# A change to a kernel

A Trainium2 kernel in Tile for eight cores. Each change is traced through the code before it is run; then its result is given, and at the end why.

## The inputs

From the reference program:

~~~python
kernel_name = 'mk_seq_postln_d1_jaxref_r8_0adee2'
~~~

The reference program's inputs, by name, type and shape, before any split over the cores:

~~~text
L0_attn_x: bfloat16 [4, 1024, 128]
L0_attn_Wq: bfloat16 [128, 128]
L0_attn_Wk: bfloat16 [128, 128]
L0_attn_Wv: bfloat16 [128, 128]
L0_attn_Wo: bfloat16 [128, 128]
L0_attn_Wg1: bfloat16 [128, 8]
L0_attn_Wg2: bfloat16 [8, 128]
L0_attn_ln_w: bfloat16 [128]
L0_attn_ln_b: bfloat16 [128]
L0_ffn_gate_w: bfloat16 [128, 8]
L0_ffn_Wg: bfloat16 [8, 128, 352]
L0_ffn_Wu: bfloat16 [8, 128, 352]
L0_ffn_Wd: bfloat16 [8, 352, 128]
L0_ffn_Sg: bfloat16 [128, 176]
L0_ffn_Su: bfloat16 [128, 176]
L0_ffn_Sd: bfloat16 [176, 128]
~~~

## The kernel

This version passes the check below.

~~~python
import numpy as np
import ml_dtypes
import concourse.bass as bass
import concourse.tile as tile
from concourse import mybir
from concourse.libnrt import (
    PhysicalAddress,
    get_dma_mask_from_physical,
    logical_to_physical_core_id,
)
BF = mybir.dt.bfloat16
FH = mybir.dt.float16
F32 = mybir.dt.float32
U32 = mybir.dt.uint32
ACT = mybir.ActivationFunctionType
ALU = mybir.AluOpType
EPS = 1e-5
NE = 8
NI = 352
NG = 2
TG = 256
NCH = 2
SC = 64.0
def input_shard_spec():
    return {"L0_attn_x": (("core_a", "core_b"), None, None)}
def _rope_tables():
    d = 8
    inv = 1.0 / 10000.0 ** (np.arange(0, d, 2, dtype=np.float32) / np.float32(d))
    pos = np.arange(1024, dtype=np.float32)
    ang = (pos[:, None] * inv[None, :].astype(np.float32)).astype(np.float32)
    cos = np.concatenate([np.cos(ang), np.cos(ang)], axis=-1)
    sin = np.concatenate([-np.sin(ang), np.sin(ang)], axis=-1)
    t = np.stack([cos, sin], axis=0).reshape(2, 2, 4, 128, 8) / 8.0
    own = t.transpose(1, 3, 0, 2, 4)
    pre = np.stack([np.zeros_like(own[0]), own[0]])
    t = np.stack([pre, own], axis=2).reshape(256, 128)
    return np.ascontiguousarray(t).astype(np.float16)
def _consts():
    ident = np.eye(128, dtype=np.float32)
    m = np.arange(128) % 64
    causal = (np.arange(64)[None, :] >= m[:, None]).astype(np.float32)
    p = np.arange(128)
    bd = (p[:, None] // 8 == p[None, :] // 8).astype(np.float32)
    cen = ident - 1.0 / 128
    return np.concatenate([ident, causal, bd, cen], axis=1).astype(np.float16)
def _identb():
    return np.eye(128, dtype=np.float32).astype(ml_dtypes.bfloat16)
def _consts32():
    p = np.arange(128)
    maskj = (((p[:, None] % 32) // 8) == np.arange(4)[None, :]).astype(np.float32)
    half = np.stack([(p < 64) * 0.5, (p >= 64) * 0.5], axis=1).astype(np.float32)
    iota8 = np.tile(np.arange(8, dtype=np.float32)[None, :], (128, 1))
    return np.concatenate([maskj, half, iota8], axis=1).astype(np.float32)
class _Ordered:
    def __init__(self, tc, engine):
        self._tc, self._engine = tc, engine
    def __getattr__(self, name):
        f = getattr(self._engine, name)
        if not callable(f):
            return f
        def call(*args, **kw):
            r = f(*args, **kw)
            if isinstance(r, bass.BassInstruction):
                self._tc.keep_in_program_order(r)
            return r
        return call
class _OrderedCore:
    def __init__(self, tc):
        self._nc = tc.nc
        for e in ("tensor", "vector", "scalar", "gpsimd"):
            setattr(self, e, _Ordered(tc, getattr(tc.nc, e)))
    def __getattr__(self, name):
        return getattr(self._nc, name)
def kernel(tc, ins, outs):
    nc = _OrderedCore(tc)
    out = outs[0]
    x = ins["L0_attn_x"]
    Wq, Wk, Wv, Wo = (ins["L0_attn_" + n] for n in ("Wq", "Wk", "Wv", "Wo"))
    Wg1, Wg2 = ins["L0_attn_Wg1"], ins["L0_attn_Wg2"]
    ln_w, ln_b = ins["L0_attn_ln_w"], ins["L0_attn_ln_b"]
    gate_w = ins["L0_ffn_gate_w"]
    Wg, Wu, Wd = ins["L0_ffn_Wg"], ins["L0_ffn_Wu"], ins["L0_ffn_Wd"]
    Sg, Su, Sd = ins["L0_ffn_Sg"], ins["L0_ffn_Su"], ins["L0_ffn_Sd"]
    rope_d = nc.inline_tensor(_rope_tables(), name="rope_tab")
    const_d = nc.inline_tensor(_consts(), name="const_tab")
    identb_d = nc.inline_tensor(_identb(), name="identb_tab")
    const32_d = nc.inline_tensor(_consts32(), name="const32_tab")
    with (
        tc.sbuf_pool(name="w", bufs=1) as wp,
        tc.sbuf_pool(name="a", bufs=2) as ap,
        tc.sbuf_pool(name="h", bufs=4) as hp,
        tc.psum_pool(name="px", bufs=4) as px,
        tc.psum_pool(name="py", bufs=3) as py,
        tc.psum_pool(name="pd", bufs=1) as pd,
        tc.tile_pool(name="dr", bufs=1, space=bass.MemoryType.DRAM) as dr,
    ):
        pp_ = [px, py]
        cb_d = dr.tile([16, 128], FH, name="cb_d")
        x_all = wp.tile([128, 2, 4, 128], BF, name="x_all")
        rope = wp.tile([128, 2, 2, 4, 8], FH, name="rope")
        cst = wp.tile([128, 448], FH, name="cst")
        identb = wp.tile([128, 128], BF, name="identb")
        cst32 = wp.tile([128, 14], F32, name="cst32")
        wall = wp.tile([128, 384], BF, name="wall")
        w12 = wp.tile([128, 128], FH, name="w12")
        wo_sb = wp.tile([128, 128], BF, name="wo_sb")
        wg1_sb = wp.tile([128, 8], BF, name="wg1_sb")
        wg2_sb = wp.tile([8, 128], BF, name="wg2_sb")
        lnw_sb = wp.tile([128, 1], BF, name="lnw_sb")
        lnb_sb = wp.tile([128, 1], BF, name="lnb_sb")
        gw_sb = wp.tile([128, 8], BF, name="gw_sb")
        wg_sb = wp.tile([128, 24 * 128], BF, name="wg_sb")
        wu_sb = wp.tile([128, 24 * 128], BF, name="wu_sb")
        wd_sb = wp.tile([128, 24, 128], BF, name="wd_sb")
        recv = [wp.tile([64 if g else 128, 8, 256], BF, name=f"recv{g}") for g in range(3)]
        fz = wp.tile([128, 256], BF, name="fz")
        nc.vector.memset(fz[:], 0.0)
        warm = wp.tile([128, 1], F32, name="warm")
        nc.vector.memset(warm[:], 0.0)
        nfill = [0]
        def fill(n):
            nfill[0] += 1
            ft = pd.tile([128, 512], F32, name=f"fill{nfill[0]}", tag="d")
            for _ in range(n):
                nc.tensor.matmul(ft[:, 0:256], lhsT=fz[:, 0:128], rhs=fz[:, 0:256], start=True, stop=True)
        nc.vector.memset(recv[0][:], 0.0)
        nc.sync.dma_start(
            out=x_all[:], in_=x[0].rearrange("(h p c) e -> p h c e", h=2, c=4)
        )
        nc.scalar.dma_start(out=identb[:], in_=identb_d[:, :])
        nc.scalar.activation(warm[:], warm[:], ACT.Silu)
        nc.gpsimd.dma_start(out=wall[:, 0:128], in_=Wq[:, :])
        nc.sync.dma_start(out=wall[:, 128:256], in_=Wk[:, :])
        ppe = nc.tensor.partition_id()
        hpe = ppe % 2
        pid = nc.sync.partition_id()
        nc.scalar.dma_start(out=wall[:, 256:384], in_=Wv[:, :])
        nc.scalar.dma_start(out=cst[:], in_=const_d[:, :])
        nc.gpsimd.dma_start(out=wo_sb[:], in_=Wo[:, :])
        nc.sync.dma_start(
            out=rope[:].rearrange("p a b c e -> p (a b c e)"),
            in_=rope_d[bass.ds((pid % 2) * 128, 128), :],
        )
        nc.gpsimd.dma_start(out=lnw_sb[:], in_=ln_w[:].rearrange("(p o) -> p o", o=1))
        nc.sync.dma_start(out=cst32[:], in_=const32_d[:, :])
        nc.gpsimd.dma_start(out=wg1_sb[:], in_=Wg1[:, :])
        nc.sync.dma_start(out=wg2_sb[:], in_=Wg2[:, :])
        nc.sync.dma_start(out=lnb_sb[:], in_=ln_b[:].rearrange("(p o) -> p o", o=1))
        nc.sync.dma_start(out=gw_sb[:], in_=gate_w[:, :])
        nc.vector.memset(wg_sb[:, 176:256], 0.0)
        nc.vector.memset(wu_sb[:, 176:256], 0.0)
        nc.vector.memset(wd_sb[:, 1, :], 0.0)
        for j in (1, 2):
            nc.vector.memset(recv[j][:], 0.0)
        nc.sync.dma_start(out=wg_sb[:, 0:176], in_=Sg[:, :])
        nc.sync.dma_start(out=wu_sb[:, 0:176], in_=Su[:, :])
        nc.sync.dma_start(out=wd_sb[:, 0, :], in_=Sd[0:128, :])
        nc.sync.dma_start(out=wd_sb[0:48, 1, :], in_=Sd[128:176, :])
        wdf = Wd[:, :, :].rearrange("e i h -> (e i) h")
        for hlf in range(2):
            es = slice(4 * hlf, 4 * hlf + 4)
            cs = slice(256 + 1408 * hlf, 256 + 1408 * hlf + 1408)
            nc.sync.dma_start(
                out=wg_sb[:, cs].rearrange("p (e i) -> p e i", e=4),
                in_=Wg[es, :, :].rearrange("e p i -> p e i"),
            )
            nc.sync.dma_start(
                out=wu_sb[:, cs].rearrange("p (e i) -> p e i", e=4),
                in_=Wu[es, :, :].rearrange("e p i -> p e i"),
            )
            nc.sync.dma_start(
                out=wd_sb[:, 2 + 11 * hlf : 13 + 11 * hlf, :],
                in_=wdf[1408 * hlf : 1408 * hlf + 1408, :].rearrange("(k p) h -> p k h", p=128),
            )
        ident = cst[:, 0:128]
        causal = cst[:, 128:192]
        bdm = cst[:, 192:320]
        cen = cst[:, 320:448]
        maskj = cst32[:, 0:4]
        half5 = cst32[:, 4:6]
        iota8 = cst32[:, 6:14]
        eps3 = wp.tile([128, 1], F32, name="eps3")
        nc.gpsimd.memset(eps3[:], EPS)
        nhalf = wp.tile([128, 4], F32, name="nhalf")
        nc.gpsimd.memset(nhalf[:], -0.5)
        r1 = [wp.tile([128, NCH, 132], F32, name=f"r1{g}") for g in range(NG)]
        for g in range(NG):
            nc.gpsimd.memset(r1[g][:, :, 128:129], float(np.sqrt(128 * EPS)))
        lnw32 = wp.tile([128, 1], F32, name="lnw32")
        w1f = wp.tile([128, 128], F32, name="w1f")
        cen32 = wp.tile([128, 128], F32, name="cen32")
        nc.gpsimd.tensor_copy(lnw32[:], lnw_sb[:])
        nc.gpsimd.tensor_scalar(
            out=w1f[:], in0=wo_sb[:], scalar1=lnw32[:, 0:1], scalar2=None, op0=ALU.mult
        )
        nc.gpsimd.tensor_copy(cen32[:], cen)
        xflat = x_all[:].rearrange("p h c e -> p (h c e)")
        xTg = [wp.tile([128, TG], BF, name=f"xT{g}") for g in range(NG)]
        xpT = wp.tile([128, 512], BF, name="xpT")
        fill(6)
        x_ps = px.tile([128, 4, 128], BF, name="x_ps", tag="mm")
        for c in range(4):
            nc.tensor.transpose(x_ps[:, c, :], xflat[:, bass.ds(hpe * 512 + c * 128, 128)], identb[:])
        for g in range(NG):
            nc.vector.tensor_copy(
                xTg[g][:].rearrange("e (p c) -> e p c", c=4),
                x_ps[:, :, g * 64 : (g + 1) * 64].rearrange("e c p -> e p c"),
            )
        def prefix_x():
            xp_ps = py.tile([128, 4, 128], BF, name="xp_ps", tag="mm")
            for c in range(4):
                nc.tensor.transpose(xp_ps[:, c, :], x_all[:, 0, c, :], identb[:])
            nc.scalar.copy(
                xpT[:].rearrange("e (p c) -> e p c", c=4), xp_ps[:].rearrange("e c p -> e p c")
            )
        qk = [wp.tile([128, NCH, 2, 128], FH, name=f"qk{g}") for g in range(NG)]
        v2 = [wp.tile([128, NCH, 2, 128], FH, name=f"v2{g}") for g in range(NG)]
        gt = [wp.tile([128, NCH, 128], FH, name=f"gt{g}") for g in range(NG)]
        qkr = [wp.tile([128, NCH, 2, 128], FH, name=f"qkr{g}") for g in range(NG)]
        def proj(g):
            for c in range(NCH):
                if c:
                    yield
                pj = pp_[g].tile([128, 384], F32, name=f"pj{g}{c}", tag="mm")
                o = c * 128
                nc.tensor.matmul(pj[:], lhsT=xTg[g][:, o : o + 128], rhs=wall[:], start=True, stop=True)
                nc.scalar.activation(
                    qk[g][:, c].rearrange("p a e -> p (a e)"), pj[:, 0:256], ACT.Silu
                )
                pjs[g].append(pj)
        pjs = [[], []]
        def v2_act(g, cs):
            for c in cs:
                for c2 in range(2):
                    nc.scalar.activation(
                        v2[g][:, c, c2, :], pjs[g][c][:, 256:384], ACT.Copy, scale=half5[:, c2 : c2 + 1]
                    )
        def v2_dve(g):
            for c in range(NCH):
                if c:
                    yield
                nc.vector.tensor_tensor(
                    out=v2[g][:, c],
                    in0=pjs[g][c][:, 256:384].unsqueeze(1).broadcast_to([128, 2, 128]),
                    in1=half5.unsqueeze(2).broadcast_to([128, 2, 128]),
                    op=ALU.mult,
                )
        def rope_apply(eng, eng2, dst, src, which, cs, rep, nm, mid=False, eng0=None):
            nch = cs.stop - cs.start
            cosb = rope[:, which, 0, cs, :].unsqueeze(2).broadcast_to([128, nch, rep, 8])
            sinv = rope[:, which, 1, cs, :]
            ta = wp.tile([128, nch, rep, 8], FH, name="ta" + nm)
            tb = wp.tile([128, nch, rep, 8], FH, name="tb" + nm)
            s3 = src.rearrange("p c (h d) -> p c h d", d=8)
            (eng0 or eng).tensor_tensor(out=ta[:], in0=s3, in1=cosb, op=ALU.mult)
            for hh in range(2):
                if hh == 1 and mid:
                    yield
                eng.tensor_tensor(
                    out=tb[:, :, :, 4 * hh : 4 * hh + 4],
                    in0=s3[:, :, :, 4 - 4 * hh : 8 - 4 * hh],
                    in1=sinv[:, :, 4 * hh : 4 * hh + 4].unsqueeze(2).broadcast_to([128, nch, rep, 4]),
                    op=ALU.mult,
                )
            if eng2 is not eng:
                yield
            eng2.tensor_tensor(
                out=dst.rearrange("p c (h d) -> p c h d", d=8), in0=ta[:], in1=tb[:], op=ALU.add
            )
        kp = [wp.tile([128, 2, 128], FH, name=f"kp{hf}") for hf in range(2)]
        vp = wp.tile([128, 4, 128], FH, name="vp")
        kpr = [wp.tile([128, 2, 128], FH, name=f"kpr{hf}") for hf in range(2)]
        def prefix_proj():
            for hf in range(2):
                if hf:
                    yield
                pp = py.tile([128, 2, 256], F32, name=f"pp{hf}", tag="mm")
                cs = slice(2 * hf, 2 * hf + 2)
                for c in range(2):
                    o = (2 * hf + c) * 128
                    nc.tensor.matmul(
                        pp[:, c, :], lhsT=xpT[:, o : o + 128], rhs=wall[:, 128:384], start=True, stop=True
                    )
                nc.scalar.activation(kp[hf][:], pp[:, :, 0:128], ACT.Silu)
                pps.append(pp)
        pps = []
        def prefix_v():
            for hf in range(2):
                if hf:
                    yield
                nc.scalar.activation(
                    vp[:, 2 * hf : 2 * hf + 2, :], pps[hf][:, :, 128:256], ACT.Copy, scale=0.5
                )
        aT = wp.tile([128, 128], F32, name="aT")
        w2 = wp.tile([128, 128], FH, name="w2")
        xb = [wp.tile([128, NCH, 128], F32, name=f"xb{g}") for g in range(NG)]
        bcol = wp.tile([128, 128], FH, name="bcol")
        def prep_w12():
            w1t_ps = pd.tile([8, 128], BF, name="w1t_ps", tag="d")
            nc.tensor.transpose(w1t_ps[:], wg1_sb[:], identb[:])
            w1t = wp.tile([8, 128], BF, name="w1t")
            nc.scalar.copy(w1t[:], w1t_ps[:])
            yield
            w12_ps = pd.tile([128, 128], F32, name="w12_ps", tag="d")
            nc.tensor.matmul(w12_ps[:], lhsT=w1t[:], rhs=wg2_sb[:], start=True, stop=True)
            nc.scalar.copy(w12[:], w12_ps[:])
        def gates(g):
            g_ps = px.tile([128, NCH, 128], F32, name=f"g_ps{g}", tag="mm")
            for c in range(NCH):
                o = c * 128
                nc.tensor.matmul(
                    g_ps[:, c, :], lhsT=xTg[g][:, o : o + 128], rhs=w12[:], start=True, stop=True
                )
            nc.scalar.activation(gt[g][:], g_ps[:], ACT.Tanh, scale=0.5)
        def prep_wo():
            aT_ps = pd.tile([128, 128], F32, name="aT_ps", tag="d")
            nc.tensor.matmul(aT_ps[:], lhsT=w1f[:], rhs=cen32[:], start=True, stop=True)
            nc.scalar.copy(aT[:], aT_ps[:])
            yield
            b_ps = pd.tile([128, 1], F32, name="b_ps", tag="d")
            nc.tensor.matmul(b_ps[:], lhsT=wo_sb[:], rhs=lnb_sb[:], start=True, stop=True)
            nc.scalar.copy(bcol[:], b_ps[:, 0:1].broadcast_to([128, 128]))
        def prep_wo2():
            w2_ps = pd.tile([128, 128], F32, name="w2_ps", tag="d")
            nc.tensor.matmul(w2_ps[:], lhsT=aT[:], rhs=cen32[:], start=True, stop=True)
            nc.scalar.activation(w2[:], w2_ps[:], ACT.Copy, scale=SC)
        def prep_xb(g):
            xb_ps = py.tile([128, NCH, 128], F32, name=f"xb_ps{g}", tag="mm")
            for c in range(NCH):
                nc.tensor.matmul(
                    xb_ps[:, c, :], lhsT=xTg[g][:, c * 128 : (c + 1) * 128], rhs=cen,
                    start=(c == 0), stop=False,
                )
                nc.tensor.matmul(
                    xb_ps[:, c, :], lhsT=bcol[:], rhs=cen, start=False, stop=(c == NCH - 1)
                )
            nc.scalar.copy(xb[g][:], xb_ps[:])
        x2T = [wp.tile([128, TG], FH, name=f"x2T{g}") for g in range(NG)]
        cw = [wp.tile([128, 8, NCH], FH, name=f"cw{g}") for g in range(NG)]
        xc = [wp.tile([128, 4 if g else 8, TG], FH, name=f"xc{g}") for g in range(NG)]
        xh = [wp.tile([128, 4, 128], FH, name=f"xh{hv}") for hv in range(2)]
        s_sbs, s_bds = {}, {}
        def states(g):
            s_ps = px.tile([128, 4, 32], F32, name=f"s_ps{g}", tag="mm")
            terms = [(kpr[c // 2][:, c % 2], vp[:, c], 4) for c in range(4)]
            for gg in range(g):
                terms += [(qkr[gg][:, c, 1], v2[gg][:, c, c2], 4) for c in range(NCH) for c2 in range(2)]
            terms += [(qkr[g][:, i // 2, 1], v2[g][:, i // 2, i % 2], 3 - i) for i in range(3)]
            for i, (kk, vv, n) in enumerate(terms):
                if i == len(terms) - 3 and g:
                    yield
                for r in range(4):
                    rows = slice(32 * r, 32 * r + 32)
                    nc.tensor.matmul(
                        s_ps[rows, 4 - n :, :],
                        lhsT=kk[:, rows],
                        rhs=vv[:, rows].unsqueeze(1).broadcast_to([128, n, 32]),
                        start=(i == 0),
                        stop=(i == len(terms) - 1),
                    )
            s_sb = ap.tile([128, 4, 32], FH, name=f"s_sb{g}", tag="s_sb")
            nc.scalar.copy(s_sb[:], s_ps[:])
            s_sbs[g] = s_sb
        def masked_states(g):
            s_sb = s_sbs[g]
            s_bd = ap.tile([128, 4, 4, 32], FH, name=f"s_bd{g}", tag="s_bd")
            nc.vector.tensor_tensor(
                out=s_bd[:],
                in0=s_sb[:].unsqueeze(2).broadcast_to([128, 4, 4, 32]),
                in1=bdm.rearrange("p (r e) -> p r e", r=4).unsqueeze(1).broadcast_to([128, 4, 4, 32]),
                op=ALU.mult,
            )
            s_bds[g] = s_bd
        def attn_a(g):
            yield from rope_apply(
                nc.vector,
                nc.vector,
                qkr[g][:].rearrange("p c a e -> p c (a e)"),
                qk[g][:].rearrange("p c a e -> p c (a e)"),
                1,
                slice(2 * g, 2 * g + 2),
                32,
                f"o{g}",
                mid=(g == 1),
            )
            yield
            tq_ps = pp_[g].tile([128, NCH, 128], FH, name=f"tq_ps{g}", tag="mm")
            tk_ps = py.tile([128, NCH, 128], FH, name=f"tk_ps{g}", tag="mm")
            qT = ap.tile([128, TG], FH, name=f"qT{g}", tag="qT")
            kT = ap.tile([128, TG], FH, name=f"kT{g}", tag="kT")
            qbd = ap.tile([128, 4, TG], FH, name=f"qbd{g}", tag="qbd")
            for a, t_ps in ((0, tq_ps), (1, tk_ps)):
                for c in range(NCH):
                    nc.tensor.transpose(t_ps[:, c, :], qkr[g][:, c, a, :], ident)
            if g:
                nc.vector.tensor_copy(kT[:], tk_ps[:].rearrange("p c n -> p (c n)"))
            else:
                nc.scalar.copy(kT[:], tk_ps[:].rearrange("p c n -> p (c n)"))
            yield
            if g:
                nc.scalar.copy(qT[:], tq_ps[:].rearrange("p c n -> p (c n)"))
            for j in range(4):
                nc.vector.tensor_scalar(
                    out=qbd[:, j, :], in0=qT[:] if g else tq_ps[:].rearrange("p c n -> p (c n)"),
                    scalar1=maskj[:, j : j + 1], scalar2=None, op0=ALU.mult,
                )
            yield
            if g == 0:
                nc.scalar.copy(qT[:], tq_ps[:].rearrange("p c n -> p (c n)"))
                yield
            em = [ap.tile([128, NCH, 4, 64], FH, name=f"em{g}{r}", tag=f"em{r}") for r in range(4)]
            def energy(r):
                rows = slice(32 * r, 32 * r + 32)
                e_ps = pp_[g].tile([128, NCH, 4, 64], F32, name=f"e_ps{g}{r}", tag="mm")
                for c in range(NCH):
                    for c2 in range(2):
                        o = c * 128 + c2 * 64
                        nc.tensor.matmul(
                            e_ps[64 * c2 : 64 * c2 + 64, c, :, :],
                            lhsT=kT[rows, o : o + 64],
                            rhs=qbd[rows, :, o : o + 64],
                            start=True,
                            stop=True,
                        )
                cb = causal.unsqueeze(1).broadcast_to([128, 8, 64])
                src = e_ps[:].rearrange("p c j n -> p (c j) n")
                eng = nc.vector
                if g == 1 and r == 0:
                    et = ap.tile([128, 8, 64], FH, name=f"et{g}{r}", tag="et")
                    nc.scalar.copy(et[:], src)
                    src = et[:]
                    eng = nc.gpsimd
                eng.tensor_tensor(
                    out=em[r][:].rearrange("p c j n -> p (c j) n"), in0=src, in1=cb, op=ALU.mult
                )
            for r in (0, 1, 2) if g == 0 else (1, 2, 3, 0):
                energy(r)
                yield
            og = ap.tile([128, NCH, 128], FH, name=f"og{g}", tag="og")
            o_ps = pp_[g].tile([128, NCH, 128], F32, name=f"o_ps{g}", tag="mm")
            order = (0, 1, 2, 3) if g == 0 else (1, 2, 3, 0)
            for r in order:
                for h in range(4 * r, 4 * r + 4):
                    for c in range(NCH):
                        for c2 in range(2):
                            nc.tensor.matmul(
                                o_ps[64 * c2 : 64 * c2 + 64, c, 8 * h : 8 * h + 8],
                                lhsT=em[r][:, c, h % 4, :],
                                rhs=v2[g][:, c, c2, 8 * h : 8 * h + 8],
                                start=(h == 4 * order[0] and c == 0),
                                stop=False,
                            )
                yield
                if g == 0 and r == 0:
                    energy(3)
                    yield
            for c in range(NCH):
                for c2 in range(2):
                    o = c * 128 + c2 * 64
                    nc.tensor.matmul(
                        o_ps[64 * c2 : 64 * c2 + 64, c, :],
                        lhsT=qT[:, o : o + 64],
                        rhs=s_bds[g][:, 2 * c + c2].rearrange("p r e -> p (r e)"),
                        start=False,
                        stop=(c == NCH - 1),
                    )
            yield
            nc.vector.scalar_tensor_tensor(
                out=og[:], in0=gt[g][:], scalar=1.0, in1=o_ps[:], op0=ALU.add, op1=ALU.mult
            )
            ogT_ps = pp_[g].tile([128, NCH, 128], FH, name=f"ogT_ps{g}", tag="mm")
            for c in range(NCH):
                nc.tensor.transpose(ogT_ps[:, c, :], og[:, c, :], ident)
            ogT = ap.tile([128, TG], FH, name=f"ogT{g}", tag="ogT")
            nc.scalar.copy(ogT[:], ogT_ps[:].rearrange("p c n -> p (c n)"))
            rs1 = ln_rs(lambda c: og[:, c, :], f"a{g}", SC * SC)[1]
            yield
            y_ps = pp_[g].tile([128, NCH, 128], F32, name=f"y_ps{g}", tag="mm")
            for c in range(NCH):
                nc.tensor.matmul(
                    y_ps[:, c, :], lhsT=ogT[:, c * 128 : (c + 1) * 128], rhs=w2[:], start=True, stop=True
                )
            yield
            ss = ap.tile([128, NCH], F32, name=f"ss{g}", tag="ss")
            sq = ap.tile([128, NCH, 132], BF, name=f"sq{g}", tag="sq")
            rs2 = ap.tile([128, NCH], F32, name=f"rs2{g}", tag="rs2")
            for c in range(NCH):
                nc.vector.scalar_tensor_tensor(
                    out=r1[g][:, c, 0:128],
                    in0=y_ps[:, c, :],
                    scalar=rs1[:, c : c + 1],
                    in1=xb[g][:, c, :],
                    op0=ALU.mult,
                    op1=ALU.add,
                )
                nc.scalar.activation(
                    sq[:, c, 0:129], r1[g][:, c, 0:129], ACT.Square,
                    scale=float(1.0 / np.sqrt(128.0)), accum_out=ss[:, c : c + 1],
                )
            nc.gpsimd.tensor_tensor(out=rs2[:], in0=ss[:], in1=nhalf[:, 0:NCH], op=ALU.pow)
            yield
            x2 = ap.tile([128, NCH, 128], FH, name=f"x2{g}", tag="x2")
            x2T_ps = pp_[g].tile([128, NCH, 128], FH, name=f"x2T_ps{g}", tag="mm")
            for c in range(NCH):
                nc.scalar.activation(x2[:, c, :], r1[g][:, c, 0:128], ACT.Copy, scale=rs2[:, c : c + 1])
                if g == 0:
                    nc.tensor.transpose(x2T_ps[:, c, :], x2[:, c, :], ident)
            yield
            if g:
                for c in range(NCH):
                    nc.tensor.transpose(x2T_ps[:, c, :], x2[:, c, :], ident)
            if g == 0:
                nc.scalar.copy(
                    x2T[g][:].rearrange("f (ch p) -> f ch p", ch=2),
                    x2T_ps[:].rearrange("f c (n ch) -> f ch (c n)", ch=2),
                )
            else:
                nc.scalar.copy(
                    x2T[g][:].rearrange("f (c ch n) -> f c ch n", c=2, ch=2),
                    x2T_ps[:].rearrange("f c (n ch) -> f c ch n", ch=2),
                )
            yield
            l_ps = pp_[g].tile([128, NCH, 8], F32, name=f"l_ps{g}", tag="mm")
            for c in range(NCH):
                nc.tensor.matmul(
                    l_ps[:, c, :], lhsT=x2T[g][:, c * 128 : (c + 1) * 128], rhs=gw_sb[:], start=True, stop=True
                )
            attn_state[g] = l_ps
        attn_state = {}
        def attn_b(g, xoff):
            l_ps = attn_state[g]
            lg = ap.tile([128, NCH, 8], F32, name=f"lg{g}", tag="lg")
            nc.vector.tensor_copy(lg[:], l_ps[:])
            mx = ap.tile([128, NCH, 8], F32, name=f"mx{g}", tag="mx")
            ix = ap.tile([128, NCH, 8], U32, name=f"ix{g}", tag="ix")
            for c in range(NCH):
                nc.vector.max(out=mx[:, c, :], in_=lg[:, c, :])
            dl = ap.tile([128, NCH], F32, name=f"dl{g}", tag="dl")
            nc.vector.tensor_tensor(out=dl[:], in0=mx[:, :, 0], in1=mx[:, :, 1], op=ALU.subtract)
            th = ap.tile([128, NCH], F32, name=f"th{g}", tag="th")
            nc.scalar.activation(th[:], dl[:], ACT.Tanh, scale=0.5)
            for c in range(NCH):
                nc.vector.max_index(out=ix[:, c, :], in_max=mx[:, c, :], in_values=lg[:, c, :])
            yield
            ixf = ap.tile([128, NCH, 2], F32, name=f"ixf{g}", tag="ixf")
            nc.vector.tensor_copy(ixf[:], ix[:, :, 0:2])
            eq = ap.tile([128, NCH, 2, 8], F32, name=f"eq{g}", tag="eq")
            nc.vector.tensor_tensor(
                out=eq[:],
                in0=ixf[:].unsqueeze(3).broadcast_to([128, NCH, 2, 8]),
                in1=iota8.unsqueeze(1).unsqueeze(1).broadcast_to([128, NCH, 2, 8]),
                op=ALU.is_equal,
            )
            ea = ap.tile([128, NCH, 8], F32, name=f"ea{g}", tag="ea")
            eb = ap.tile([128, NCH, 8], F32, name=f"eb{g}", tag="eb")
            nc.gpsimd.tensor_tensor(out=ea[:], in0=eq[:, :, 0, :], in1=eq[:, :, 1, :], op=ALU.add)
            nc.gpsimd.tensor_tensor(out=eb[:], in0=eq[:, :, 0, :], in1=eq[:, :, 1, :], op=ALU.subtract)
            ec = ap.tile([128, NCH, 8], F32, name=f"ec{g}", tag="ec")
            nc.gpsimd.tensor_tensor(
                out=ec[:], in0=eb[:], in1=th[:].unsqueeze(2).broadcast_to([128, NCH, 8]), op=ALU.mult
            )
            nc.gpsimd.tensor_tensor(
                out=cw[g][:].rearrange("p e c -> p c e"), in0=ec[:], in1=ea[:], op=ALU.add
            )
            yield
            def xc_pe(ep):
                cb_ps = (py if g or ep > 1 else px).tile([128, 2, TG], F32, name=f"cb{g}{ep}", tag="mm")
                for k in range(2):
                    for c in range(NCH):
                        nc.tensor.matmul(
                            cb_ps[:, k, c * 128 : (c + 1) * 128],
                            lhsT=cw[g][:, 2 * ep + k, c : c + 1].broadcast_to([128, 128]),
                            rhs=ident,
                            start=True,
                            stop=True,
                        )
                xo = xc[g][:, 2 * ep : 2 * ep + 2, :]
                x2b = x2T[g][:].unsqueeze(1).broadcast_to([128, 2, TG])
                if ep in xoff:
                    cbs = ap.tile([128, 2, TG], FH, name=f"cbs{g}{ep}", tag="cbs")
                    nc.scalar.activation(cbs[:], cb_ps[:], ACT.Copy, scale=0.5)
                    nc.gpsimd.tensor_tensor(out=xo, in0=cbs[:], in1=x2b, op=ALU.mult)
                else:
                    nc.vector.scalar_tensor_tensor(
                        out=xo, in0=cb_ps[:], scalar=0.5, in1=x2b, op0=ALU.mult, op1=ALU.mult
                    )
            if g:
                cT_ps = py.tile([16, 128], FH, name="cT_ps", tag="mm")
                nc.tensor.transpose(cT_ps[:], cw[g][:].rearrange("p e c -> p (e c)"), ident)
                cT = ap.tile([16, 128], FH, name="cT", tag="cT")
                nc.scalar.activation(cT[:], cT_ps[:], ACT.Copy, scale=0.5)
                nc.sync.dma_start(out=cb_d[:], in_=cT[:])
                cbs = wp.tile([128, 4, TG], FH, name="cbs1")
                nc.sync.dma_start(
                    out=cbs[:].rearrange("p e t -> p (e t)"),
                    in_=cb_d[8:, :].rearrange("r t -> (r t)").unsqueeze(0).broadcast_to([128, 4 * TG]),
                )
                yield
                for ep in range(2):
                    xc_pe(ep)
                    yield
                for hv in range(2):
                    cols = slice(128 * hv, 128 * hv + 128)
                    (nc.gpsimd if hv else nc.vector).tensor_tensor(
                        out=xh[hv][:],
                        in0=cbs[:, :, cols],
                        in1=x2T[g][:, cols].unsqueeze(1).broadcast_to([128, 4, 128]),
                        op=ALU.mult,
                    )
                    yield
                return
            for ep in range(4):
                xc_pe(ep)
                yield
        def ln_rs(src, nm, vscale):
            st = ap.tile([128, NCH, 6], F32, name="st" + nm, tag="st")
            mv = ap.tile([128, NCH, 2], F32, name="mv" + nm, tag="mv")
            rs = ap.tile([128, NCH], F32, name="rs" + nm, tag="rs")
            for c in range(NCH):
                nc.vector.bn_stats(st[:, c, :], src(c))
            for c in range(NCH):
                nc.vector.bn_aggr(mv[:, c, :], st[:, c, :])
            ve = ap.tile([128, NCH], F32, name="ve" + nm, tag="ve")
            nc.vector.tensor_scalar(
                out=ve[:], in0=mv[:, :, 1], scalar1=float(vscale), scalar2=EPS, op0=ALU.mult, op1=ALU.add
            )
            nc.gpsimd.tensor_tensor(out=rs[:], in0=ve[:], in1=nhalf[:, 0:NCH], op=ALU.pow)
            return mv, rs
        res = [wp.tile([128, NCH, 128], BF, name=f"res{g}") for g in range(NG)]
        def mpool(g, pi):
            return py if pi % 3 == 2 and (g or pi > 3) else px
        sgs = [[], []]
        def moe_g(g):
            for pi in range(12):
                gp = mpool(g, pi).tile([128, 2, TG], F32, name=f"gp{g}{pi}", tag="mm")
                for k in range(2):
                    i = 2 * pi + k
                    nc.tensor.matmul(
                        gp[:, k, :], lhsT=wg_sb[:, i * 128 : (i + 1) * 128], rhs=x2T[g][:], start=True, stop=True
                    )
                sg = hp.tile([128, 2, TG], BF, name=f"sg{g}{pi}", tag=f"sg{g}")
                nc.scalar.activation(sg[:], gp[:], ACT.Silu)
                sgs[g].append(sg)
                yield
        def moe(g, mg):
            d_ps = None
            pend = []
            def down():
                nonlocal d_ps
                i0, ht = pend.pop(0)
                if i0 == 0:
                    if g:
                        d_ps = py.tile([128, NCH, 128], F32, name=f"d{g}", tag="mm")
                    else:
                        d_ps = pd.tile([128, NCH, 128], F32, name=f"d{g}", tag="d")
                    for c in range(NCH):
                        nc.tensor.matmul(
                            d_ps[:, c, :], lhsT=x2T[g][:, c * 128 : (c + 1) * 128], rhs=ident,
                            start=(c == 0), stop=False,
                        )
                for k in range(2):
                    for c in range(NCH):
                        nc.tensor.matmul(
                            d_ps[:, c, :],
                            lhsT=ht[:, k, c * 128 : (c + 1) * 128],
                            rhs=wd_sb[:, i0 + k, :],
                            start=False,
                            stop=(i0 + k == 23 and c == NCH - 1),
                        )
            def back(pi, up, sg):
                ht = hp.tile([128, 2, TG], BF, name=f"ht{g}{pi}", tag=f"ht{g}")
                nc.vector.tensor_tensor(out=ht[:], in0=up[:], in1=sg[:], op=ALU.mult)
                pend.append((2 * pi, ht))
                if len(pend) > 1:
                    down()
            last = []
            for pi in range(12):
                if len(sgs[g]) <= pi:
                    step(mg)
                up = mpool(g, pi).tile([128, 2, TG], F32, name=f"up{g}{pi}", tag="mm")
                for k in range(2):
                    i = 2 * pi + k
                    wu_i = wu_sb[:, i * 128 : (i + 1) * 128]
                    if i < 2:
                        nc.tensor.matmul(up[:, k, :], lhsT=wu_i, rhs=x2T[g][:], start=True, stop=True)
                        continue
                    e0 = (i - 2) * 128 // NI
                    e1 = ((i - 1) * 128 - 1) // NI
                    b = e1 * NI - (i - 2) * 128 if e0 != e1 else 0
                    nc.tensor.matmul(up[:, k, :], lhsT=wu_i, rhs=xc[g][:, e1, :], start=True, stop=True)
                    if b:
                        nc.tensor.matmul(
                            up[0:b, k, :], lhsT=wu_i[:, 0:b], rhs=xc[g][:, e0, :], start=True, stop=True
                        )
                last.append((pi, up, sgs[g][pi]))
                if len(last) > (2 if g else 1):
                    back(*last.pop(0))
                yield
            while last:
                back(*last.pop(0))
            while pend:
                down()
            yield
            if g == 0:
                junk = ap.tile([128, NCH, 128], BF, name="junk", tag="junk")
                sm = wp.tile([128, NCH], F32, name="sm")
                sq3 = wp.tile([128, NCH], F32, name="sq3")
                for c in range(NCH):
                    nc.scalar.activation(
                        junk[:, c, :], d_ps[:, c, :], ACT.Copy, scale=1.0 / 128, accum_out=sm[:, c : c + 1]
                    )
                    nc.scalar.activation(
                        junk[:, c, :], d_ps[:, c, :], ACT.Square,
                        scale=float(1.0 / np.sqrt(128.0)), accum_out=sq3[:, c : c + 1],
                    )
                m2 = wp.tile([128, NCH], F32, name="m2")
                rs3 = wp.tile([128, NCH], F32, name="rs3")
                nm3 = wp.tile([128, NCH], F32, name="nm3")
                nc.gpsimd.tensor_tensor(out=m2[:], in0=sm[:], in1=sm[:], op=ALU.mult)
                nc.gpsimd.tensor_tensor(out=sq3[:], in0=sq3[:], in1=m2[:], op=ALU.subtract)
                nc.gpsimd.tensor_scalar(
                    out=sq3[:], in0=sq3[:], scalar1=0.0, scalar2=EPS, op0=ALU.max, op1=ALU.add
                )
                nc.gpsimd.tensor_tensor(out=rs3[:], in0=sq3[:], in1=nhalf[:, 0:NCH], op=ALU.pow)
                nc.gpsimd.tensor_scalar(
                    out=nm3[:], in0=sm[:], scalar1=-1.0, scalar2=None, op0=ALU.mult
                )
                nc.gpsimd.tensor_tensor(out=nm3[:], in0=nm3[:], in1=rs3[:], op=ALU.mult)
                yield
                for c in range(NCH):
                    nc.scalar.activation(
                        res[g][:, c, :], d_ps[:, c, :], ACT.Identity, bias=nm3[:, c : c + 1],
                        scale=rs3[:, c : c + 1],
                    )
                return
        sgh = [[], []]
        resh = [wp.tile([128, 128], BF, name=f"resh{hv}") for hv in range(2)]
        def hpool(hv, qi):
            return py if (6 * hv + qi) % 3 == 2 else px
        def moe_gh(hv):
            cols = slice(128 * hv, 128 * hv + 128)
            for qi in range(6):
                gp = hpool(hv, qi).tile([128, 4, 128], F32, name=f"gh{hv}{qi}", tag="mm")
                for k in range(4):
                    i = 4 * qi + k
                    nc.tensor.matmul(
                        gp[:, k, :], lhsT=wg_sb[:, i * 128 : (i + 1) * 128], rhs=x2T[1][:, cols],
                        start=True, stop=True,
                    )
                sg = hp.tile([128, 4, 128], BF, name=f"sgh{hv}{qi}", tag="sg1")
                nc.scalar.activation(sg[:], gp[:], ACT.Silu)
                sgh[hv].append(sg)
                yield
        def moe_h(hv, mg):
            cols = slice(128 * hv, 128 * hv + 128)
            def xce(e):
                return xc[1][:, e, cols] if e < 4 else xh[hv][:, e - 4, :]
            dt = []
            def down(qi, ht):
                if qi == 0:
                    if hv:
                        dt.append(pd.tile([128, 128], F32, name=f"dh{hv}", tag="d"))
                    else:
                        dt.append(py.tile([128, 128], F32, name=f"dh{hv}", tag="mm"))
                    nc.tensor.matmul(dt[0][:], lhsT=x2T[1][:, cols], rhs=ident, start=True, stop=False)
                for k in range(4):
                    i = 4 * qi + k
                    nc.tensor.matmul(
                        dt[0][:], lhsT=ht[k], rhs=wd_sb[:, i, :], start=False, stop=(i == 23)
                    )
            last, pend = [], []
            def back():
                qi, up = last.pop(0)
                ht = hp.tile([128, 4, 128], BF, name=f"hth{hv}{qi}", tag="ht1")
                if hv and qi == 5:
                    ht2 = hp.tile([128, 2, 128], BF, name="hth15b", tag="ht15b")
                    nc.vector.tensor_tensor(
                        out=ht[:, 0:2, :], in0=up[:, 0:2, :], in1=sgh[hv][qi][:, 0:2, :], op=ALU.mult
                    )
                    nc.vector.tensor_tensor(
                        out=ht2[:], in0=up[:, 2:4, :], in1=sgh[hv][qi][:, 2:4, :], op=ALU.mult
                    )
                    parts = [ht[:, 0, :], ht[:, 1, :], ht2[:, 0, :], ht2[:, 1, :]]
                else:
                    nc.vector.tensor_tensor(out=ht[:], in0=up[:], in1=sgh[hv][qi][:], op=ALU.mult)
                    parts = [ht[:, k, :] for k in range(4)]
                pend.append((qi, parts))
                if len(pend) > 1:
                    down(*pend.pop(0))
            for qi in range(6):
                if len(sgh[hv]) <= qi:
                    step(mg)
                up = hpool(hv, qi).tile([128, 4, 128], F32, name=f"uh{hv}{qi}", tag="mm")
                for k in range(4):
                    i = 4 * qi + k
                    wu_i = wu_sb[:, i * 128 : (i + 1) * 128]
                    if i < 2:
                        nc.tensor.matmul(up[:, k, :], lhsT=wu_i, rhs=x2T[1][:, cols], start=True, stop=True)
                        continue
                    e0 = (i - 2) * 128 // NI
                    e1 = ((i - 1) * 128 - 1) // NI
                    b = e1 * NI - (i - 2) * 128 if e0 != e1 else 0
                    nc.tensor.matmul(up[:, k, :], lhsT=wu_i, rhs=xce(e1), start=True, stop=True)
                    if b:
                        nc.tensor.matmul(up[0:b, k, :], lhsT=wu_i[:, 0:b], rhs=xce(e0), start=True, stop=True)
                last.append((qi, up))
                if len(last) > (1 if hv else 2):
                    back()
                yield
            while last:
                back()
                yield
            down(*pend.pop(0))
            yield
            d_ps = dt[0]
            st3 = wp.tile([128, 6], F32, name=f"st3{hv}")
            mv3 = wp.tile([128, 2], F32, name=f"mv3{hv}")
            rs3 = wp.tile([128, 1], F32, name=f"rs3{hv}")
            sd3 = wp.tile([128, 1], F32, name=f"sd3{hv}")
            if hv:
                nc.scalar.activation(warm[:], warm[:], ACT.Sqrt)
            nc.vector.bn_stats(st3[:], d_ps[:])
            nc.vector.bn_aggr(mv3[:], st3[:])
            if hv:
                nc.scalar.activation(sd3[:], mv3[:, 1:2], ACT.Sqrt, bias=eps3[:, 0:1])
                nc.vector.reciprocal(rs3[:], sd3[:])
            else:
                nc.gpsimd.tensor_scalar(
                    out=sd3[:], in0=mv3[:, 1:2], scalar1=EPS, scalar2=None, op0=ALU.add
                )
                nc.gpsimd.tensor_tensor(out=rs3[:], in0=sd3[:], in1=nhalf[:, 0:1], op=ALU.pow)
            yield
            nc.vector.tensor_scalar(
                out=resh[hv][:], in0=d_ps[:], scalar1=mv3[:, 0:1], scalar2=rs3[:, 0:1],
                op0=ALU.subtract, op1=ALU.mult,
            )
        out_f = out[:, :, :].rearrange("b n e -> (b n) e")
        o0 = out_f.rearrange("(r g p c) e -> g p r (c e)", r=8, g=NG, c=NCH)[0]
        oh = out_f.rearrange("(r g h q c) e -> g h q r (c e)", r=8, g=NG, h=2, c=2)[1]
        def send(cc, j):
            if j == 0:
                o, parts = o0, [(res[0][:].rearrange("p c e -> p (c e)"), slice(0, 256))]
            else:
                o = oh[j - 1]
                parts = [(resh[j - 1][64 * c : 64 * c + 64, :], slice(128 * c, 128 * c + 128)) for c in range(2)]
            for src, cs in parts:
                nc.sync.dma_start(out=o[:, 0, cs], in_=src)
            for arm in tc.SwitchCoreId([mybir.EngineType.Pool], n=128):
                rank = arm.logical % 8
                base = logical_to_physical_core_id(arm.logical - rank)
                tgt = PhysicalAddress.from_phys(base)
                if rank:
                    for src, cs in parts:
                        cc.remote_dma(
                            recv[j][:, rank, cs],
                            src,
                            remote_sem=cc.sems[j],
                            pid=tgt.pnc,
                            routing_id=tgt.rid,
                            dma_engine_mask=get_dma_mask_from_physical(arm.pa.phys, base),
                        )
                else:
                    if j == 0:
                        cc.wait_entry_barrier(synchronizes=[recv[0][:]])
                    tot = 0
                    for r in range(1, 8):
                        src_r = logical_to_physical_core_id(arm.logical + r)
                        tot += len(parts) * get_dma_mask_from_physical(src_r, base).bit_count()
                    cc.wait_inc(cc.sems[j], tot, acquire=[recv[j][:]])
            nc.sync.dma_start(out=o[:, 1:8, :], in_=recv[j][:, 1:8, :])
        def drain(gen):
            for _ in gen:
                pass
        def step(gen, n=1):
            for _ in range(n):
                if next(gen, "end") == "end":
                    return False
            return True
        a0, a1 = attn_a(0), attn_a(1)
        b0, b1 = attn_b(0, (1, 2, 3)), attn_b(1, (0, 1))
        j1, w12g, pfx, pfv, wog = proj(1), prep_w12(), prefix_proj(), prefix_v(), prep_wo()
        fill(2)
        drain(proj(0))
        prefix_x()
        step(w12g)
        fx = px.tile([128, 512], F32, name="fx", tag="mm")
        def fillx(n):
            for _ in range(n):
                nc.tensor.matmul(fx[:, 0:256], lhsT=fz[:, 0:128], rhs=fz[:, 0:256], start=True, stop=True)
        fillx(3)
        step(pfx)
        step(wog)
        fillx(1)
        v2g = v2_dve(0)
        step(a0)
        step(v2g)
        step(a0)
        step(pfx)
        step(pfv)
        drain(rope_apply(nc.gpsimd, nc.gpsimd, kpr[0][:], kp[0][:], 0, slice(0, 2), 16, "p0"))
        step(a0)
        step(w12g)
        fillx(3)
        step(a0)
        step(pfv)
        drain(v2g)
        drain(
            rope_apply(nc.gpsimd, nc.gpsimd, kpr[1][:], kp[1][:], 0, slice(2, 4), 16, "p1", eng0=nc.vector)
        )
        step(a0)
        fill(2)
        step(a0)
        step(a0)
        gates(0)
        drain(wog)
        step(a0)
        step(a0)
        drain(states(0))
        step(a0)
        step(a0)
        masked_states(0)
        step(a0)
        step(a0)
        prep_wo2()
        step(j1)
        step(a0)
        prep_xb(0)
        step(j1)
        step(a0)
        step(v2_dve(1))
        v2_act(1, (1,))
        s1 = states(1)
        step(s1)
        step(a0)
        step(a1)
        gates(1)
        prep_xb(1)
        step(a1)
        fill(4)
        step(a1)
        step(a0)
        step(a1)
        step(a0)
        drain(s1)
        fill(3)
        drain(a0)
        with tc.collective(
            replica_groups=[list(range(8))], shared_outs=[r[:] for r in recv], sems=3
        ) as cc:
            g0 = moe_g(0)
            m0 = moe(0, g0)
            ga, gb = moe_gh(0), moe_gh(1)
            ma, mb = moe_h(0, ga), moe_h(1, gb)
            step(b0)
            step(m0)
            step(b0)
            step(a1)
            step(g0)
            fill(2)
            step(a1)
            step(a1)
            step(g0)
            masked_states(1)
            step(a1)
            step(g0)
            fill(2)
            step(a1)
            step(b0)
            step(b0)
            step(b0)
            step(a1)
            step(a1)
            step(a1)
            step(a1)
            step(g0)
            step(m0)
            step(a1)
            step(m0)
            step(a1)
            step(a1)
            step(g0)
            step(m0)
            step(a1)
            step(m0)
            step(m0)
            step(a1)
            step(g0)
            step(b0)
            step(m0)
            drain(a1)
            step(g0)
            step(m0)
            step(b1)
            step(b1)
            step(m0)
            step(m0)
            step(b1)
            step(b1)
            step(m0)
            step(b1)
            step(ga)
            step(m0)
            step(ma)
            step(ga)
            step(ma)
            step(ga)
            step(m0)
            step(ma)
            step(ga)
            step(b1)
            step(m0)
            step(b1)
            step(ma)
            step(ga)
            drain(b1)
            step(ma)
            step(ga)
            drain(m0)
            step(ma)
            step(gb)
            send(cc, 0)
            step(ma)
            step(mb)
            step(gb)
            step(ma)
            step(mb)
            step(gb)
            step(ma)
            step(mb)
            step(gb)
            step(mb)
            step(gb)
            step(gb)
            step(ma)
            step(mb)
            drain(ma)
            step(mb)
            send(cc, 1)
            drain(mb)
            send(cc, 2)
~~~

## The check

Each version is built for the chip and then run in the instruction-level simulator with its race detector on. The run must end, and the outputs must be finite and agree with the reference within bounds. A version can fail by a data race, a semaphore race, a deadlock, NaN or inf, wrong values, a read of memory that it has not written, or a refusal by the build. The simulator fills memory that was never written with NaN and refuses most reads of bytes that still belong to an earlier tile. Tile gives a tile its slot at its first write; tiles of one tag take their slots in the order in which the code first writes them, while other ready work may be reordered; a deadlock over slots is found when the kernel is built.

## Change 1, to the kernel above

~~~diff
--- before.py
+++ after.py
@@ -963,32 +963,31 @@
             masked_states(1)
             step(a1)
             step(g0)
-            fill(2)
+            step(b0)
             step(a1)
             step(b0)
             step(b0)
+            step(a1)
+            step(a1)
+            step(a1)
+            step(a1)
+            step(g0)
+            step(m0)
+            step(a1)
             step(b0)
-            step(a1)
-            step(a1)
-            step(a1)
+            step(m0)
             step(a1)
             step(g0)
             step(m0)
             step(a1)
-            step(m0)
-            step(a1)
-            step(a1)
+            step(a1)
+            step(m0)
             step(g0)
             step(m0)
             step(a1)
             step(m0)
-            step(m0)
-            step(a1)
             step(g0)
-            step(b0)
-            step(m0)
             drain(a1)
-            step(g0)
             step(m0)
             step(b1)
             step(b1)
~~~

### Trace

1. The diff rewrites one run of schedule calls inside the collective.
 - Hunk a: `fill(2)` (pool `pd`, tag "d") becomes `step(b0)`, which is `xc_pe(0)` (px bank, `xc[0]` experts 0-1).
 - Hunk b: `a1` four times, `g0`, `m0`, `a1` now precede a later `step(b0)`, which is `xc_pe(3)` (py bank, tag "cbs").
 - Hunk c: later `a1`, `m0`, `g0` calls are reordered (px and py "mm", `sg0`, `ht0`, `d0`), and the old late `step(b0)` goes.
 - No shape, index or explicit semaphore changes.

2. Counts over the edited stretch. From the `a1` after `masked_states(1)` to the drain, `a1` is stepped 11 times before and after. `m0` is stepped 7 times up to the one after the drain, in both. `g0`, after the one that precedes the replaced `fill(2)`, is stepped 4 times in both. `b0` gets 6 steps overall in both, which covers its two table steps and four `xc_pe` calls. So the unchanged tail starts in the same state.

3. Does any up matmul read `xc[0]` before it is written? `m0` step 1 is pi=0, i=0,1: shared weights, no `xc`. Step 2 is pi=1, i=2,3: e1=0, written by `xc_pe(0)`. New order puts `xc_pe(0)`, (1), (2) before it. `xc_pe(3)` precedes step 3 (pi=2, i=4,5, experts 0-1). pi=9, i=18 reads experts 5 and 6, pi=11 reads 7; all are written by then. The inputs `cw[0]` and `x2T[0]` come from `b0` step 2 and the last `step(a0)` before `drain(a0)`.

4. Tag "sg0", bufs=4. `m0` step 1 pulls sg0; three `g0` steps make sg1, sg2, sg3. The next `g0` wants a fifth slot while sg0 to sg3 are live. Does it block for ever? Its release is `back(0)` inside the `m0` step that follows at once. That multiply on the vector engine needs only up0 and sg0, already produced, and no scalar instruction behind the waiting Silu. So it runs and frees the slot. Then sg5 is allocated after `back(1)` with 2, 3, 4 live; sg6 after `back(3)` with 4, 5; sg7 after `back(5)` with 6 alone. All fit.

5. Pool `px`, 4 banks: `mpool` puts pi = 0-4, 6, 7 here, plus cb00 and cb01. At the tight spot of step 4, up0, gp4 and up1 are live: three. An up tile is held until the next `m0` step, so at most two ups and one gp coexist. No cycle.

6. Pool `py`, 3 banks. Energies free theirs within the step: vector multiply, or scalar copy to `et`. `o_ps1` opens at `a1` step 9 and closes at the `og` read in step 14; cb02 is short-lived beside it. In step 14 `ogT_ps1` is freed by its scalar copy. cb03 follows, freed by the `cbs` activation. `y_ps1` lives from step 15 to 16, beside gp05. up05 lives from `m0` step 6 to 7, beside `x2T_ps1`. `l_ps1` at the drain waits for `b1`. Peak is two.

7. Pool `pd`, one bank. Is a fill allocated while `d0` is open? `d0` is first written by `down()` in `m0` step 3. The last fill is the remaining `fill(2)`, earlier than `masked_states(1)`. Removing the other deletes matmuls on `fz` that nothing reads.

8. Accumulation groups. The Trainium skill on PSUM says a first matmul clears bits over its bank and quadrants only. `o_ps1` and `d0` stay open across other work, but that work writes tiles in other banks, as each live tile has its own. No group loses its bits.

9. Order inside `a1`. `masked_states(1)` precedes step 13, which reads `s_bds[1]`. `rs1`, `xb[1]`, `w2` precede their readers in steps 15 and 16; `rs2` precedes the `x2` activation in step 17. The adjacent steps 16 and 17 merely run back to back, and Tile derives the waits from the accesses. `attn_state[1]` is set by the drain before `b1` starts.

10. Tag "cbs", 2 slots: cbs01, cbs02, cbs03 each have a gpsimd multiply as reader, traced directly after the write. cbs03 follows the reader of cbs01, so a slot comes free. The pow of `ln_rs` now precedes that multiply on gpsimd, with no dependence between them.

11. Weighing: counts match, experts are written before use, and bank peaks stay under 4, 3 and 1. The riskiest place is the fifth `sg0` tile, closed by `back(*last.pop(0))` in the next `m0` step. The forecast is that the version passes.

Verdict before the run: it passes the check (chance of passing: 93 in 100).

### Result

The version passed the check.

## Why change 1 passed

A near version read memory that it had not written, or went out of bounds:

~~~text
concourse.bass_interp.WorkerFailure: Worker process crashed during simulation: 1 (exit code 1), 2 (exit code 1), 3 (exit code 1), 4 (exit code 1), 5 (exit code 1), 6 (exit code 1), 7 (exit code 1), 8 (exit code 1)
Worker 1 raised RuntimeError: Attempt to read data for sbuf tensor xc0_226 (id: 59) accessed memory that's uninitialized
(The other workers' errors are in this exception's `raised`, and on stderr.)
~~~

From that version to this one:

~~~diff
--- before.py
+++ after.py
@@ -964,7 +964,5 @@
             step(a1)
             step(g0)
-            step(m0)
-            step(a1)
-            step(a1)
+            step(b0)
             step(a1)
             step(b0)
@@ -972,6 +970,8 @@
             step(a1)
             step(a1)
-            step(b0)
+            step(a1)
+            step(a1)
             step(g0)
+            step(m0)
             step(a1)
             step(b0)
~~~

The change could most easily have broken in the first `xc[0]` read. The second `m0` step (pi=1, i=2 and 3) takes the line `rhs=xc[g][:, e1, :]` with e1=0, since `((i - 1) * 128 - 1) // NI` is 127 // 352 and 255 // 352. Expert 0 is written only by `xc_pe(0)`, the third `b0` step. Two `b0` steps precede `masked_states(1)`, so the added `step(b0)` is that third step. Two more follow before the second `m0` step, and `xc_pe(3)` comes before the third.

The near version had a `step(m0)` right after `step(a1)`, `step(g0)`, ahead of any third `b0` step. Its up matmul therefore read `xc[0]` when nothing had been traced as writing it. The message names `xc0_226` as uninitialized, which fits. Hunk 1 takes that `step(m0)` out and puts `step(b0)` there; hunk 2 puts `step(m0)` back after the first three expert pairs.

The deciding rule comes from the code and the message: a generator's read must be traced after the generator step that writes the bytes. Tile can order a read only behind writes already traced, so it supplies no wait on a later one.

On a chip. No chip run of this version is shown, and a pass in the simulator leaves that open.

The trace in hindsight. The forecast was right. Step 3 decided it: it placed `xc_pe(0)` to `xc_pe(2)` before the second `m0` step, the very order the near version lacked. Recounted: 11 `a1` steps, 7 `m0` steps, 4 `g0` steps and 6 `b0` steps, all as stated. pi=2 needs experts 0 and 1, pi=3 first needs 2, pi=6 needs 4, i=18 needs 5 and 6. `sg0` occupancy, `d0` opening in the third `m0` step, and a `py` peak of two also recount. No step's conclusion is false, but two details are: step 11's "under" fails for `pd`, whose one bank `d0` fills, and step 10's "now" marks no change, since `a1` step 14, with the pow of `ln_rs`, already came before the last `step(b0)` in the kernel before the change. The pass settles, for the build and simulator, the doubt over the fifth `sg0` tile in step 4. The final weighing ranked that slot above the `xc[0]` order as the riskiest place, although the near run broke on the latter.

To carry over. When generator steps are reordered by hand, count each generator's steps and work out which slice each consumer step first reads, then confirm the producer's matching step is traced earlier; equal totals at the end do not show this.
